# A change to a kernel

A Trainium2 kernel in raw Bass. Each change is traced through the code before it is run; then its result is given, and at the end why.

## The inputs

The reference program's inputs, by name, type and shape:

~~~text
L0_attn_x: float32 [8, 1024, 128]
L0_attn_ln_w: float32 [128]
L0_attn_ln_b: float32 [128]
L0_attn_in_proj_w: float32 [128, 800]
L0_attn_conv_w: float32 [512, 4]
L0_attn_conv_b: float32 [512]
L0_attn_dt_bias: float32 [32]
L0_attn_A_log: float32 [32]
L0_attn_D_skip: float32 [32]
L0_attn_rms_w: float32 [256]
L0_attn_out_proj_w: float32 [256, 128]
L0_attn_mlp_w1: float32 [128, 512]
L0_attn_mlp_b1: float32 [512]
L0_attn_mlp_w2: float32 [512, 128]
L0_attn_mlp_b2: float32 [128]
L0_ffn_Wr: float32 [128, 8]
L0_ffn_br: float32 [8]
L0_ffn_W1: float32 [8, 128, 512]
L0_ffn_b1: float32 [8, 512]
L0_ffn_W2: float32 [8, 512, 128]
L0_ffn_b2: float32 [8, 128]
~~~

## The kernel

This version passes the check below. Parts that the changes do not touch are left out, as marked.

~~~python
from contextlib import ExitStack
import concourse.bass as bass
from concourse import mybir
F32 = mybir.dt.float32
BF16 = mybir.dt.bfloat16
I32 = mybir.dt.int32
U32 = mybir.dt.uint32
ALU = mybir.AluOpType
ACT = mybir.ActivationFunctionType
AX = mybir.AxisListType
P = 128
SEQS, LEN, D = 8, 1024, 128
STEPS = LEN // P
TILES = SEQS * STEPS
TOKENS = SEQS * LEN
# ... lines 16 to 20 left out
CHUNK = 64
# ... lines 22 to 25 left out
CAP = -(-12 * TOKENS // (10 * EXPERTS))
# ... lines 27 to 31 left out
FILLS = 2 * TOKENS // (8 * P)
ROWLEN = D + 2
STEEP = 2.0 ** 100
FAR = 65536.0
def need(eng, sem, t, back=0):
    value = t + 1 - back
    if not isinstance(value, int) or value > 0:
        eng.wait_ge(sem, value)
carrier = [None]
def need_apart(eng, sem, t, back=0):
    need(eng, sem, t, back)
# ... lines 43 to 60 left out
def build(nc, x, ln_w, ln_b, in_proj_w, conv_w, conv_b, dt_bias, A_log, D_skip, rms_w, out_proj_w,
          mlp_w1, mlp_b1, mlp_w2, mlp_b2, Wr, br, W1, b1, W2, b2, out):
    table = nc.dram_tensor("token_rows", (TOKENS, ROWLEN), F32, kind="Internal").ap()
    choice = nc.dram_tensor("choice_rows", (2 * TOKENS, D), F32, kind="Internal").ap()
    decays = nc.dram_tensor("decay_rows", (2, P, TILES * HEADS), F32, kind="Internal").ap()
    with ExitStack() as ctx:
        ctx.enter_context(nc.allow_non_contiguous_dma(reason="columns of a few hundred biases, one element a partition"))
        def sb(name, shape, dt=F32):
            return ctx.enter_context(nc.sbuf_tensor(name, shape, dt))
        stage_sems = []
        carrier[0] = nc.alloc_semaphore(name="carrier")
        def sem(name):
            s = nc.alloc_semaphore(name=name)
            stage_sems.append(s)
            return s
# ... lines 76 to 83 left out
        eps = sb("eps", [P, 1])
        steep = sb("steep", [1, 1], I32)
        zrow = sb("zrow", [P, 8 * D])
# ... lines 87 to 92 left out
        b2row = sb("b2row", [P, D])
# ... lines 94 to 99 left out
        w_out = sb("w_out", [P, 2, D])
        w_m1 = sb("w_m1", [P, FF])
        w_m2 = sb("w_m2", [P, NF, D])
        w_r = sb("w_r", [P, EXPERTS])
        mean = sb("mean", [P, TILES])
        rstd = sb("rstd", [P, TILES])
        ssq = sb("ssq", [P, TILES])
        token_of, choice_of = (sb(n, [P, COLS], U32) for n in ("token_of", "choice_of"))
        is_other, is_first = (sb(n, [P, COLS]) for n in ("is_other", "is_first"))
        logits = sb("logits", [P, TILES, EXPERTS])
        arena = sb("arena", [P, 72 * XBLK])
        xT = arena[:, :].rearrange("p (t c) -> p t c", c=XBLK)
        x1 = arena[:, 0:TILES * D].rearrange("p (t d) -> p t d", d=D)
        arena2 = sb("arena2", [P, TILES * ROWLEN])
        dec = arena2[:, 0:4 * TILES * HEADS].rearrange("p (f t h) -> p f t h", f=4, h=HEADS)
        pre, post, gapA, gapB = (dec[:, f] for f in range(4))
        rows = arena2[:, :].rearrange("p (t c) -> p t c", c=ROWLEN)
        arena3 = sb("arena3", [P, TILES * D])
        proj = arena3[:, :].rearrange("p (t d) -> p t d", d=D)
        tmp = arena3[:, :].rearrange("p (f t h) -> p f t h", f=4, h=HEADS)
        dt, da, tail, work = (tmp[:, f] for f in range(4))
        mv = sb("moments", [P, TILES, 2])
        with ExitStack() as st:
            st.callback(stage_over)
            def sbt(name, shape, dt=F32):
                return st.enter_context(nc.sbuf_tensor(name, shape, dt))
            def pst(name, shape):
                return st.enter_context(nc.psum_tensor(name, shape, F32))
            ONACT = 2
            QUARTERS = STEPS // 2
            QT = TILES // QUARTERS
# ... lines 131 to 133 left out
            xall = sbt("n_x", [P, TILES, D])
            hn = sbt("n_hn", [P, 2, SEQS, D])
            hc = sbt("n_hc", [P, SEQS - ONACT, D])
            stats = sbt("n_stats", [P, TILES, 6])
            sd2, scale2, sd1, shift2 = (sbt("n_" + n, [P, TILES]) for n in ("sd2", "scale2", "sd1", "shift2"))
# ... lines 139 to 141 left out
            wo = sbt("n_wo", [P, 2, D])
# ... lines 143 to 150 left out
            s_x = [sem(f"n_x{g}") for g in range(STEPS)]
            (loaded, s_first, s_zrow, s_mask, s_ident, s_ones, s_masks, s_eps, s_stat, s_agg, s_root, s_sc, s_sh, s_hna, s_hc, s_hnp,
             s_turn, s_aff, s_halo, s_raw, s_raws, s_back, s_rawr, s_min, s_exp, s_ln, s_a, s_neg, s_dt, s_da, s_pc, s_post, s_pre,
             s_pg, s_gap, s_fin, s_all, s_fold) = (
                 sem("n_" + n) for n in (
                     "loaded", "first", "zrow", "mask", "ident", "ones", "masks", "eps", "stat", "agg", "root", "sc", "sh", "hna", "hc",
# ... lines 157 to 159 left out
            block = st.enter_context(nc.Block())
            def group(g):
                return slice(SEQS * g, SEQS * (g + 1))
# ... lines 163 to 167 left out
            def _(sp):
                for g in range(STEPS):
                    sp.dma_start(xall[:, group(g), :], x_v[g]).then_inc(s_x[g], 16)
# ... lines 171 to 183 left out
                assert len(loads) == LOADS
                for dst, src in loads:
                    sp.dma_start(dst, src).then_inc(loaded, 16)
                zeros = choice.rearrange("(n p r) d -> n p (r d)", p=P, r=8)
                sp.wait_ge(s_zrow, 1)
                for n in range(2 * TOKENS // (8 * P)):
                    sp.dma_start(zeros[n], zrow[:, :]).then_inc(filled, 16)
                sp.wait_ge(loaded, 16 * LOADS)
                need(sp, s_dt, QUARTERS - 1)
                sp.dma_start(decays[0], flat_all(dt)).then_inc(spilled, 16)
                need(sp, s_da, QUARTERS - 1)
                sp.dma_start(decays[1], flat_all(da)).then_inc(spilled, 16)
            @block.gpsimd
            def _(g_):
                g_.memset(ones[:, :], 1.0).then_inc(s_ones, 1)
                g_.memset(eps[:, :], EPS).then_inc(s_eps, 1)
# ... lines 200 to 205 left out
                g_.memset(xT[:, 0:SEQS, 0:HALO], 0.0).then_inc(s_halo, 1)
                n = 6
                g_.wait_ge(s_mask, n)
                def keep(ap, base, step, chan, cmp=ALU.is_ge, fill=0.0):
                    nonlocal n
                    g_.affine_select(out=ap, in_=ap, compare_op=cmp, fill=fill, base=base,
                                     pattern=[[step, ap.shape[-1]]], channel_multiplier=chan).then_inc(s_mask, 1)
# ... lines 213 to 216 left out
                for q in range(4):
                    part = centre[:, 32 * q:32 * q + 32]
                    if q % 2:
                        keep(part, 32 * q, 1, -1)
                        keep(part, -32 * q, 0, 1)
                    else:
                        keep(part, -32 * q - 1, -1, 1)
                        keep(part, 32 * q + 31, 0, -1)
                g_.sem_inc(s_masks, 1)
                def apply(g):
                    t = slice(SEQS * g + ONACT, SEQS * (g + 1))
                    wide = [P, SEQS - ONACT, D]
# ... lines 229 to 234 left out
                    g_.tensor_tensor(hn[:, g % 2, ONACT:SEQS, :], hc[:, :, :], scale2[:, t].unsqueeze(2).broadcast_to(wide),
# ... lines 236 to 239 left out
                for g in range(STEPS):
# ... lines 241 to 243 left out
                for c in range(P // CHUNK):
                    part = causal[:, CHUNK * c:CHUNK * (c + 1)]
                    keep(part, CHUNK * c, 1, -1)
                    keep(part, -CHUNK * c, 0, 1)
                halo(STEPS - 3)
                halo(STEPS - 2)
            @block.tensor
            def _(pe):
# ... lines 252 to 254 left out
                def turn(g):
# ... lines 256 to 258 left out
                    for b in range(SEQS):
# ... lines 260 to 275 left out
                def sums(q):
                    need(pe, s_da, q)
                    if q >= 2:
                        need(pe, s_aff, STEPS - 1)
                    pe.matmul(pC[q], centre[:, :], flat(da, q), start=True, stop=True).then_inc(s_pc, 1)
                def gaps(h):
                    c0, c1, c2 = 2 * QC * h, 2 * QC * h + QC, 2 * QC * h + 2 * QC
                    da_all = flat_all(da)
                    def rows_of(r, a0, a1, bank, at, first):
                        r = slice(32 * r, 32 * (r + 1))
# ... lines 286 to 305 left out
                for g in range(STEPS):
# ... lines 307 to 323 left out
            def _(a):
# ... lines 325 to 329 left out
                assert len(first) == FIRST
# ... lines 331 to 333 left out
                a.activation(warm[:, :], eps[:, :], ACT.Sqrt, bias=eps2[:, 0:1])
                def root(g):
                    need(a, s_agg, g)
                    a.activation(sd2[:, group(g)], mv[:, group(g), 1], ACT.Sqrt, bias=eps2[:, 0:1], scale=1.0 + EPS).then_inc(s_root, 1)
                def apply(g):
                    need(a, s_sh, g)
                    need(a, s_turn, g, 2)
                    for b in range(ONACT):
                        t = SEQS * g + b
                        i = a.activation(hn[:, g % 2, b, :], xall[:, t, :], ACT.Identity, bias=shift2[:, t:t + 1], scale=scale2[:, t:t + 1])
                    i.then_inc(s_hna, 1)
                def affine(g):
                    need(a, s_turn, g)
                    for h in range(2):
                        t = SEQS * g + 4 * h
                        i = a.activation(xT[:, t:t + 4, HALO:XBLK], pT[g % 2][:, h, :].rearrange("p (t c) -> p t c", c=P),
                                         ACT.Identity, bias=lnb[:, 0:1], scale=lnw[:, 0:1])
# ... lines 351 to 358 left out
                def ln(q):
                    need(a, s_exp, q)
                    a.activation(flat(work, q), flat(work, q), ACT.Ln, bias=1.0).then_inc(s_ln, 1)
                def powers(q):
                    need(a, s_pc, q)
                    a.activation(flat(pre, q), pC[q], ACT.Exp, scale=-1.0).then_inc(s_pre, 1)
                    a.activation(flat(post, q), pC[q], ACT.Exp).then_inc(s_post, 1)
                for g in range(STEPS):
# ... lines 367 to 375 left out
                apply(STEPS - 1)
                affine(STEPS - 2)
                kept(QUARTERS - 2)
                a.activation(sd1[:, :], mv[:, :, 1], ACT.Sqrt, bias=eps[:, 0:1]).then_inc(s_root, 1)
# ... lines 380 to 382 left out
                affine(STEPS - 1)
# ... lines 384 to 395 left out
            def _(v):
                def statistics(g):
                    v.wait_ge(s_x[g], 16)
                    for b in range(SEQS):
                        i = v.bn_stats(stats[:, SEQS * g + b, :], xall[:, SEQS * g + b, :])
                    i.then_inc(s_stat, 1)
                def moments(g):
                    need(v, s_stat, g)
                    for b in range(SEQS):
                        i = v.bn_aggr(mv[:, SEQS * g + b, :], stats[:, SEQS * g + b, :])
                    i.then_inc(s_agg, 1)
                def invert(g):
                    need(v, s_root, g)
                    v.reciprocal(scale2[:, group(g)], sd2[:, group(g)]).then_inc(s_sc, 1)
                def shift(g):
                    need(v, s_sc, g)
                    need(v, s_agg, g)
                    v.scalar_tensor_tensor(out=shift2[:, group(g)], in0=mv[:, group(g), 0], scalar=-1.0, in1=scale2[:, group(g)],
                                           op0=ALU.mult, op1=ALU.mult).then_inc(s_sh, 1)
# ... lines 415 to 432 left out
                for g in range(STEPS):
# ... lines 434 to 437 left out
                    if g >= 1:
                        shift(g - 1)
# ... lines 440 to 444 left out
                invert(STEPS - 1)
                shift(STEPS - 1)
# ... lines 447 to 449 left out
                need(v, s_root, STEPS)
                v.reciprocal(rstd[:, :], sd1[:, :]).then_inc(s_all, 1)
# ... lines 452 to 465 left out
        with ExitStack() as st:
            st.callback(stage_over)
            G2 = 2
            PAIRS = TILES // G2
            W = G2 * P
            WI = G2 * INNER
            BACK = SEQS // G2
            def sbt(name, shape, dt=F32):
                return st.enter_context(nc.sbuf_tensor(name, shape, dt))
            def pst(name, shape=[P, 512]):
                return st.enter_context(nc.psum_tensor(name, shape, F32))
# ... lines 477 to 484 left out
            state = sbt("s_state", [P, SEQS, INNER])
# ... lines 486 to 501 left out
            (s_z0, s_ptx, s_ptb, s_xt, s_bt, s_bs, s_cs, s_pg, s_gm, s_xa, s_dx, s_ps, s_sa, s_ua, s_sb, s_st, s_py, s_y1,
             s_y2, s_pz, s_zs, s_yg, s_sq, s_pyt, s_yt, s_po, s_o) = (sem("s_" + n) for n in (
                 "zero", "ptx", "ptb", "xt", "bt", "bs", "cs", "pg", "gm", "xa", "dx", "ps", "sa", "ua", "sb", "st", "py", "y1",
                 "y2", "pz", "zs", "yg", "sq", "pyt", "yt", "po", "o"))
            s_u, s_tap0, s_tap1, s_tap2, s_tap3 = ([sem(f"s_{n}{m}") for m in range(4)] for n in ("u", "ta", "tb", "tc", "td"))
            s_tap = [s_tap0, s_tap1, s_tap2, s_tap3]
            s_far, s_ext, s_inv, s_all, s_row = (sem("s_" + n) for n in ("far", "ext", "inv", "all", "row"))
            block = st.enter_context(nc.Block())
# ... lines 510 to 526 left out
            def _(sp):
                sp.sem_inc(carrier[0], 1)
            @block.gpsimd
            def _(g):
                def carry_a(p):
                    need(g, s_py, p, 3)
                    need(g, s_ua, p, 3)
                    need(g, s_st, p, BACK)
                    g.tensor_tensor(heads(sa[:, p % 3, :]), heads(mine(p)), spread(gapA, p), ALU.mult).then_inc(s_sa, 1)
                def scale(p):
# ... lines 537 to 555 left out
                staged([(1, carry_a), (1, scale), (3, gated), (1, skip)])
            @block.tensor
            def _(pe):
# ... lines 559 to 581 left out
                def gram(p):
# ... lines 583 to 585 left out
                    for t in range(G2):
                        r = slice(P * t, P * (t + 1))
# ... lines 588 to 594 left out
                def states(p):
                    need(pe, s_bt, p)
                    need(pe, s_xa, p)
                    need(pe, s_st, p, 1)
                    for t in range(G2):
                        for c in range(2):
                            r = slice(CHUNK * c, CHUNK * (c + 1))
# ... lines 602 to 604 left out
                def outputs(p):
                    need(pe, s_gm, p)
                    need(pe, s_y1, p, 1)
                    for t in range(G2):
                        n = slice(INNER * t, INNER * (t + 1))
# ... lines 610 to 613 left out
                    for t in range(G2):
                        n = slice(INNER * t, INNER * (t + 1))
                        for c, carried in enumerate((sa[:, p % 3, n], sB[:, p % 2, n])):
                            r = slice(CHUNK * c, CHUNK * (c + 1))
# ... lines 618 to 639 left out
            def _(a):
                def first_tap(m):
                    def stage(p):
# ... lines 643 to 650 left out
                        a.activation(by_tile(cv[:, p % 2, m, :]), columns(m)[:, :, 0:P], ACT.Identity,
                                     bias=tap_b[:, m:m + 1], scale=tap_w[:, m, 0:1]).then_inc(s_tap[0][m], 1)
# ... lines 653 to 691 left out
            def _(v):
# ... lines 693 to 714 left out
                def add_b(p):
                    need(v, s_sb, p)
                    v.tensor_tensor(mine(p), sB[:, p % 2, :], pS[1][:, 0:WI], ALU.add).then_inc(s_st, 1)
# ... lines 718 to 721 left out
                def extremes_of(p):
                    if 4 <= p < 12:
                        k = p - 4
                        part = post[:, TILES // 4 * (k // 2):TILES // 4 * (k // 2 + 1), :].rearrange("p t h -> p (t h)")
                        v.tensor_reduce(extremes[:, 4 * (k % 2) + k // 2:4 * (k % 2) + k // 2 + 1], part, AX.X,
# ... lines 727 to 731 left out
                    if p == 15:
                        v.wait_ge(s_ext, 2)
                        v.reciprocal(inverse[:, :], extreme[:, 1:2]).then_inc(s_inv, 1)
# ... lines 735 to 746 left out
        with nc.If(is_steep > 0):
            with ExitStack() as st:
                st.callback(stage_over)
                def sbt(name, shape, dt=F32):
                    return st.enter_context(nc.sbuf_tensor(name, shape, dt))
                def pst(name, shape=[P, 512]):
                    return st.enter_context(nc.psum_tensor(name, shape, F32))
# ... lines 754 to 762 left out
                state = sbt("g_state", [P, SEQS, INNER])
# ... lines 764 to 766 left out
                (s_masks, s_const, s_done, s_u, s_tap, s_xs, s_b, s_c, s_z, s_pz, s_ptr, s_xt, s_bt, s_da, s_sums, s_exp, s_pg,
                 s_g, s_xd, s_xr, s_dx, s_ud, s_pd, s_ed, s_w, s_py, s_pi, s_ps, s_dec, s_ya, s_yb, s_yc, s_yg, s_pyt, s_yt,
                 s_po) = (sem("g_" + n) for n in (
                     "masks", "const", "done", "u", "tap", "xs", "b", "c", "z", "pz", "ptr", "xt", "bt", "da", "sums", "exp", "pg",
                     "g", "xd", "xr", "dx", "ud", "pd", "ed", "w", "py", "pi", "ps", "dec", "ya", "yb", "yc", "yg", "pyt", "yt",
                     "po"))
                s_dts = sem("g_dts")
                block = st.enter_context(nc.Block())
# ... lines 775 to 783 left out
                def _(sp):
                    sp.wait_ge(spilled, 32)
                    sp.dma_start(dts.rearrange("p t h -> p (t h)"), decays[0]).then_inc(s_dts, 16)
                    sp.dma_start(das.rearrange("p t h -> p (t h)"), decays[1]).then_inc(s_dts, 16)
# ... lines 788 to 797 left out
                def _(pe):
                    pe.wait_ge(s_masks, 4)
                    with pe.Fori(0, TILES) as t:
# ... lines 801 to 830 left out
                        pe.matmul(pS[:, 0:INNER], cs[:, :], at_tile(state, t & (SEQS - 1)), start=True, stop=True).then_inc(s_pi, 1)
# ... lines 832 to 843 left out
                def _(a):
                    with a.Fori(0, TILES) as t:
                        need(a, s_u, t)
                        for m in range(4):
                            i = a.activation(cv[:, m, :], pU[m // 2][:, XBLK * (m % 2):XBLK * (m % 2) + P], ACT.Identity,
                                             bias=tap_b[:, m:m + 1], scale=tap_w[:, m, 0:1])
# ... lines 850 to 871 left out
                def _(v):
# ... lines 873 to 877 left out
                    with v.Fori(0, TILES) as t:
# ... lines 879 to 910 left out
                        mine = at_tile(state, t & (SEQS - 1))
# ... lines 912 to 915 left out
        with ExitStack() as st:
            st.callback(stage_over)
            NB, G = 4, 2
            GROUPS, N = TILES // G, G * P
            def sbt(name, shape, dt=F32):
                return st.enter_context(nc.sbuf_tensor(name, shape, dt))
            def pst(name, shape=[P, 512]):
                return st.enter_context(nc.psum_tensor(name, shape, F32))
            root_y, sd_y, minus_m, mr = (sbt("m_" + n, [P, TILES]) for n in ("rooty", "sdy", "mm", "mr"))
            res = sbt("m_res", [P, NB, G, D])
            h0 = sbt("m_h0", [P, NB, G, D])
            h0b = sbt("m_h0b", [P, 8, G, D])
            stats = sbt("m_stats", [P, 3, NB, G, 6])
            mv = sbt("m_mv", [P, 3, NB, G, 2])
            sd = sbt("m_sd", [P, 3, NB, G])
            rs = sbt("m_rs", [P, 3, NB, G])
            hn = sbt("m_hn", [P, NB, G, D])
            hT = sbt("m_hT", [P, NB, N])
            h1 = sbt("m_h1", [P, NB, NF, N])
            at = sbt("m_at", [P, NB, G, D])
            un = sbt("m_un", [P, NB, G, D])
            xl = sbt("m_xl", [P, NB, G, D])
# ... lines 938 to 941 left out
            s_x = [sem(f"m_x{k}") for k in range(2)]
            (s_r, s_res, s_h0, s_h0b, s_pT, s_hT, s_ph, s_h1a, s_h1b, s_pm, s_at, s_un, s_x1, s_xl, s_keep, s_px, s_xlT, s_pl,
             s_lg, s_hn, s_extra) = (sem("m_" + n) for n in (
                 "r", "res", "h0", "h0b", "pT", "hT", "ph", "h1a", "h1b", "pm", "at", "un", "xone", "xl", "keep", "px",
                 "xlT", "pl", "lg", "hn", "extra"))
            s_ph2 = sem("m_ph2")
            s_extra2 = sem("m_extra2")
            s_st = [sem(f"m_st{i}") for i in range(3)]
            s_var = [sem(f"m_var{i}") for i in range(3)]
            s_sd = [sem(f"m_sd{i}") for i in range(3)]
            s_rs = [sem(f"m_rs{i}") for i in range(3)]
            x_v = x.rearrange("b (s p) d -> s p b d", p=P)
            block = st.enter_context(nc.Block())
            def skewed8(eng, stages):
                skewed(eng, GROUPS, 8, 16, stages)
            @block.sync
            def _(sp):
                for k in range(2):
                    sp.dma_start(rows[:, bass.ds(SEQS * k, SEQS), 0:D], x_v[k]).then_inc(s_x[k], 16)
                with sp.Fori(1, STEPS // 2) as j:
                    for k in range(2):
                        sp.wait_ge(s_x[k], 16 * j)
                        sp.dma_start(rows[:, bass.ds(2 * SEQS * j + SEQS * k, SEQS), 0:D],
# ... lines 965 to 968 left out
            def _(g_):
                def residual_bias(g, m):
                    need_apart(g_, s_h0, g)
                    need_apart(g_, s_at, g, 8)
                    g_.tensor_tensor(h0b[:, m], h0[:, m % NB], b2row[:, :].unsqueeze(1).broadcast_to([P, G, D]), ALU.add).then_inc(s_h0b, 1)
                def add_x(g, m):
                    need_apart(g_, s_un, g)
                    g_.tensor_tensor(tiles(x1, g), rows[:, bass.ds(G * g, G), 0:D], un[:, m % NB], ALU.add).then_inc(s_x1, 1)
                def keep(g, m):
                    need_apart(g_, s_xl, g)
                    g_.tensor_copy(rows[:, bass.ds(G * g, G), 0:D], xl[:, m % NB]).then_inc(s_keep, 1)
# ... lines 980 to 984 left out
            def _(a):
                def root(n):
                    def stage(g, m):
                        k = m % NB
                        need(a, s_var[n], g)
                        need(a, s_rs[n], g, NB)
                        a.activation(sd[:, n, k], mv[:, n, k, :, 1], ACT.Sqrt, bias=eps[:, 0:1]).then_inc(s_sd[n], 1)
                    return stage
                def centre_x(g, m):
                    a.wait_ge(s_x[m // 4], 16 * (g // 8 + 1) if isinstance(g, int) else 16 * ((g - m) >> 3) + 16)
                    need(a, s_h0, g, NB)
                    for i in range(G):
                        t = bass.ds(G * g + i, 1)
                        ins = a.activation(res[:, m % NB, i, :], rows[:, t, 0:D].rearrange("p a d -> p (a d)"), ACT.Identity, bias=minus_m[:, t], scale=rstd[:, t])
                    ins.then_inc(s_res, 1)
                def turned(g, m):
                    need(a, s_pT, g)
                    need(a, s_ph, g, NB)
                    a.activation(hT[:, m % NB, :], pT[:, 0:N], ACT.Identity, bias=lnb[:, 0:1], scale=lnw[:, 0:1]).then_inc(s_hT, 1)
                def relus(g, m):
                    need(a, s_pm, g, NB)
                    for half_, (ready, done) in enumerate(((s_ph, s_h1a), (s_ph2, s_h1b))):
                        need(a, ready, g)
                        for c in range(2 * half_, 2 * half_ + 2):
                            ins = a.activation(h1[:, m % NB, c, :], pH[half_][:, N * (c % 2):N * (c % 2 + 1)], ACT.Relu,
                                               bias=b1_col[:, c:c + 1])
# ... lines 1011 to 1015 left out
                a.activation(sd_y[:, :], ssq[:, :], ACT.Sqrt, bias=eps[:, 0:1], scale=1.0 / INNER).then_inc(s_extra2, 1)
# ... lines 1017 to 1019 left out
            def _(v):
                def x1_of(g):
                    return lambda i: x1[:, bass.ds(G * g + i, 1), :].rearrange("p a d -> p (a d)")
                def statistics(n, of):
                    def stage(g, m):
                        need(v, s_rs[n], g, NB)
                        need(v, (s_h0, s_at, s_x1)[n], g)
                        for i in range(G):
                            ins = v.bn_stats(stats[:, n, m % NB, i, :], of(g, m % NB)(i))
                        ins.then_inc(s_st[n], 1)
                    return stage
                def moments(n):
                    def stage(g, m):
                        need_apart(v, s_st[n], g)
                        for i in range(G):
                            ins = v.bn_aggr(mv[:, n, m % NB, i, :], stats[:, n, m % NB, i, :])
                        ins.then_inc(s_var[n], 1)
                    return stage
                def normed(n, dst, src, k, done):
                    for i in range(G):
                        ins = v.tensor_scalar(dst[:, k, i, :], src(i), mv[:, n, k, i, 0:1], rs[:, n, k, i:i + 1],
# ... lines 1041 to 1058 left out
                def apply0(g, m):
                    need(v, s_rs[0], g)
# ... lines 1061 to 1067 left out
                def apply1(g, m):
                    need(v, s_rs[1], g)
                    need(v, s_x1, g, NB)
                    normed(1, un, of_at(g, m % NB), m % NB, s_un)
                def apply2(g, m):
                    need(v, s_rs[2], g)
# ... lines 1074 to 1080 left out
                def invert(n):
                    def stage(g, m):
                        need(v, s_sd[n], g)
                        v.reciprocal(rs[:, n, m % NB], sd[:, n, m % NB]).then_inc(s_rs[n], 1)
                    return stage
                v.wait_ge(s_extra2, 1)
                v.reciprocal(root_y[:, :], sd_y[:, :]).then_inc(s_r, 1)
# ... lines 1088 to 1129 left out
        with ExitStack() as st:
            st.callback(stage_over)
            def sbt(name, shape, dt=F32):
                return st.enter_context(nc.sbuf_tensor(name, shape, dt))
            def pst(name, shape=[P, 512]):
                return st.enter_context(nc.psum_tensor(name, shape, F32))
            E = EXPERTS
            pr, eq, w, gt_, f1, f2, gates, selq = (sbt("r_" + n, [P, TILES, E]) for n in (
                "pr", "eq", "w", "gt", "f1", "f2", "gates", "selq"))
            rev = sbt("r_rev", [P, E])
            mx, sm, m1, m2, wm = (sbt("r_" + n, [P, TILES]) for n in ("mx", "sm", "m1", "m2", "wm"))
            slot, part_i = (sbt("r_" + n, [P, TILES], I32) for n in ("slot", "part"))
            col_of, lane_of, high = (sbt("r_" + n, [P, 2 * TILES, 2], BF16) for n in ("col", "lane", "high"))
# ... lines 1143 to 1145 left out
            SETS = 2 * TILES // SET
# ... lines 1147 to 1151 left out
            s_hot, s_mm, s_rows = sem("r_hot"), sem("r_mm"), sem("r_rows")
            s_here, s_high, s_low, s_bits = (sem("r_" + n) for n in ("here", "high", "low", "bits"))
# ... lines 1154 to 1168 left out
            s_c, s_v, s_ex, s_exp, s_q, s_pg, s_tot, s_end, s_off, s_pos, s_pi, s_go = (
                sem("r_" + n) for n in ("c", "v", "ex", "exp", "q", "pg", "tot", "end", "off", "pos", "pi", "go"))
            s_digit, s_cand, s_later, s_found, s_cnt_v, s_cnt_a, s_hi, s_low_i, s_lo, s_fine, s_half = (
                sem("r_" + n) for n in ("digit", "cand", "later", "found", "cnt_v", "cnt_a", "hi", "low_i", "lo", "fine", "half_"))
            LOW = 7
            COARSE, FINE = 10, 4
            ROUNDS = COARSE + FINE
            unit = [1.0] * COARSE + [2.0 ** -LOW] * FINE
            step = [5.0 ** (COARSE - 1 - i) for i in range(COARSE)] + [5.0 ** (FINE - 1 - i) * 2.0 ** -LOW for i in range(FINE)]
            start_of = [(step[i], 2 * step[i], unit[i] / 2 - 3 * step[i], unit[i] / 2 - 4 * step[i]) for i in range(ROUNDS)]
            starts = sbt("r_starts", [P, ROUNDS, 4])
            moves = sbt("r_moves", [P, ROUNDS, 4])
            block = st.enter_context(nc.Block())
# ... lines 1182 to 1195 left out
            def over_e(ap):
                return ap.unsqueeze(2).broadcast_to([P, TILES, E])
# ... lines 1198 to 1200 left out
            def _(g):
# ... lines 1202 to 1204 left out
                for c in range(2):
                    g.iota(high[:, TILES * c:TILES * (c + 1), :], [[1, STEPS], [STEPS, SEQS], [0, 2]], base=1 + TILES * c, channel_multiplier=0,
# ... lines 1207 to 1228 left out
                for i in range(ROUNDS):
                    for o in range(4):
                        g.memset(starts[:, i, o:o + 1], start_of[i][o])
                    g.memset(moves[:, i, 0:2], step[i])
                    ins = g.memset(moves[:, i, 2:4], -step[i])
                ins.then_inc(s_bits, 1)
            @block.sync
            def _(sp):
                rows_d = table.rearrange("(b s p) c -> s p b c", s=STEPS, p=P)
                sp.wait_ge(s_go, 2)
                for step in range(STEPS):
                    sp.dma_start(rows_d[step], rows[:, SEQS * step:SEQS * (step + 1), :]).then_inc(s_rows, 16)
                sp.wait_ge(s_rows, 16 * STEPS)
            @block.scalar
            def _(a):
# ... lines 1244 to 1246 left out
                a.activation(lo[:, :], lo_i[:, :], ACT.Copy, scale=2.0 ** -LOW).then_inc(s_lo, 1)
                def counted_above(i):
# ... lines 1249 to 1251 left out
                    for o in range(2):
                        ins = a.activation(signs[:, o, :], src[:, :], ACT.Sign, bias=cand[:, 2 + o:3 + o], accum_out=cnt_a[:, o:o + 1])
# ... lines 1254 to 1256 left out
                def low_digit(j, k):
# ... lines 1258 to 1260 left out
                    a.activation(digits[:, k, :, 1, :], here[:, k], ACT.Identity, scale=own[:, 0:1]).then_inc(s_low, 1)
# ... lines 1262 to 1294 left out
            def _(v):
# ... lines 1296 to 1300 left out
                def best(src, top, first, weight):
                    link(v.tensor_reduce(top, src, AX.X, ALU.max))
                    link(v.tensor_tensor(eq[:, :, :], src, over_e(top), ALU.is_equal))
                    link(v.tensor_tensor(w[:, :, :], eq[:, :, :], rev[:, :].unsqueeze(1).broadcast_to([P, TILES, E]), ALU.mult))
# ... lines 1305 to 1311 left out
                link(v.reciprocal(mx[:, :], sm[:, :]))
# ... lines 1313 to 1322 left out
                v.tensor_copy(rows[:, :, D], m1[:, :]).then_inc(s_go, 1)
                v.tensor_copy(rows[:, :, D + 1], m2[:, :]).then_inc(s_go, 1)
# ... lines 1325 to 1406 left out
                for c, f in enumerate((f1, f2)):
# ... lines 1408 to 1411 left out
                    link(v.tensor_copy(lane_of[:, TILES * c:TILES * (c + 1), :], part_i[:, :].unsqueeze(2).broadcast_to([P, TILES, 2])))
                    link(v.tensor_scalar(part_i[:, :], slot[:, :], 7, None, ALU.logical_shift_right))
                    link(v.tensor_copy(col_of[:, TILES * c:TILES * (c + 1), :], part_i[:, :].unsqueeze(2).broadcast_to([P, TILES, 2])))
                def mark(j, k):
                    i = 4 * j + k
                    need(v, s_low, i, 4)
                    v.tensor_tensor(paired(here[:, k]), counted(cols, COLS), twice(col_of, i, COLS), ALU.is_equal).then_inc(s_here, 1)
                    need(v, s_mm, i, 4)
                    v.tensor_tensor(paired(hot[:, k]), counted(lanes, P), twice(lane_of, i, P), ALU.is_equal).then_inc(s_hot, 1)
                    need(v, s_here, i)
                    v.tensor_tensor(paired(digits[:, k, :, 0, :]), paired(here[:, k]), twice(high, i, COLS), ALU.mult).then_inc(s_high, 1)
                sets(v, mark)
                v.wait_ge(s_mm, SETS)
                link(v.tensor_copy(acc[:, :, :].rearrange("p d c -> p (d c)"), pL[:, 0:2 * COLS]))
                link(v.scalar_tensor_tensor(out=vals[:, :], in0=acc[:, 0, :], scalar=float(P), in1=acc[:, 1, :],
                                            op0=ALU.mult, op1=ALU.add))
                link(v.tensor_scalar(vals[:, :], vals[:, :], -float(P), None, ALU.add))
                link(v.tensor_scalar(vacant[:, :], acc[:, 0, :], 0.0, FAR + P, ALU.is_equal, ALU.mult))
                link(v.tensor_scalar(is_other[:, :], vals[:, :], float(TOKENS), None, ALU.is_ge))
                link(v.tensor_scalar(is_first[:, :], is_other[:, :], -1.0, 1.0, ALU.mult, ALU.add))
                link(v.tensor_tensor(acc[:, 1, :], vals[:, :], vacant[:, :], ALU.add))
                link(v.tensor_copy(choice_of[:, :], acc[:, 1, :]))
                link(v.scalar_tensor_tensor(out=vals[:, :], in0=is_other[:, :], scalar=-float(TOKENS), in1=vals[:, :],
                                            op0=ALU.mult, op1=ALU.add))
                link(v.tensor_scalar(vals[:, :], vals[:, :], 0.0, None, ALU.max))
                link(v.tensor_copy(token_of[:, :], vals[:, :]))
        with ExitStack() as st:
            st.callback(stage_over)
            sizes = []
            for e in range(EXPERTS):
                sizes += (2, 4, 4) if e == 0 else (4, 4, 2) if e == EXPERTS - 1 else (4, 3, 3)
            TOTAL = len(sizes)
            STEP = TOTAL // EXPERTS
            starts = [sum(sizes[:n]) for n in range(TOTAL + 1)]
            assert starts[TOTAL] == COLS
            WIDE = 4
            RING = 8
            LAG = 5
            NR = EXPERTS * NF + EXPERTS
            def sbt(name, shape, dt=F32):
                return st.enter_context(nc.sbuf_tensor(name, shape, dt))
            def pst(name, shape=[P, 512]):
                return st.enter_context(nc.psum_tensor(name, shape, F32))
            xg = arena2[:, 0:RING * WIDE * ROWLEN].rearrange("p (k i c) -> p k i c", k=RING, c=ROWLEN)
            yo = arena3[:, 0:RING * WIDE * D].rearrange("p (k i d) -> p k i d", k=RING, d=D)
            g1, g2, gate = (sbt("e_" + n, [P, RING, WIDE]) for n in ("g1", "g2", "gate"))
            xgT = sbt("e_xgT", [P, 3, WIDE * P])
            hb = sbt("e_h", [P, 2, NF, WIDE * P])
            oT = sbt("e_oT", [P, 2, WIDE * P])
            we1 = sbt("e_w1", [P, 2, FF])
            we2 = sbt("e_w2", [P, 2, NF, D])
# ... lines 1463 to 1484 stand in the diff
                        if 0 <= i - lag < steps:
                            stage(i - lag)
            pT = [pst("e_pT0"), pst("e_pT1")]
            pH = [pst(f"e_pH{c}") for c in range(NF)]
            pO, pB = pst("e_pO"), pst("e_pB")
            s_we = [sem("e_we0"), sem("e_we1")]
            s_xg = [sem(f"e_xg{k}") for k in range(RING)]
            s_scat = [sem(f"e_scat{k}") for k in range(RING)]
            (s_rows, s_turned, s_bias, s_g1, s_g2, s_gate, s_pt, s_xgT, s_ph, s_h, s_po, s_o, s_pb, s_yo) = (
                sem("e_" + n) for n in ("rows", "turned", "bias", "g1", "g2", "gate", "pt", "xgT", "ph", "h", "po", "o", "pb", "yo"))
            block = st.enter_context(nc.Block())
            def staged(stages):
                in_turn(TOTAL, stages)
            def expert(n):
                return n // STEP
            def columns(n):
                return slice(starts[n], starts[n + 1])
            def blocks_upto(n):
                return sum(sizes[m] for m in range(n % RING, n + 1, RING))
            def arrived(eng, n):
                eng.wait_ge(s_xg[n % RING], 16 * blocks_upto(n))
            def weights(eng, n):
                eng.wait_ge(s_we[expert(n) % 2], 32 * (expert(n) // 2 + 1))
            @block.sync
            def _(sp):
                sp.dma_start(brows[0:EXPERTS * NF, :], b1.rearrange("e (c p) -> (e c) p", p=P)).then_inc(s_rows, 16)
                sp.dma_start(brows[EXPERTS * NF:NR, :], b2).then_inc(s_rows, 16)
                for e in range(EXPERTS):
                    if e >= 2:
                        need(sp, s_po, STEP * (e - 1) - 1)
                    sp.dma_start(we1[:, e % 2, :], W1[e]).then_inc(s_we[e % 2], 16)
                    sp.dma_start(we2[:, e % 2], W2[e].rearrange("(c p) d -> p c d", p=P)).then_inc(s_we[e % 2], 16)
# ... lines 1517 to 1527 stand in the diff
            def _(g):
                def fetch(n):
                    need(g, s_pt, n, RING)
                    need(g, s_g1, n, RING)
                    need(g, s_g2, n, RING)
                    for i in range(sizes[n]):
                        c = starts[n] + i
                        g.indirect_dma_start(xg[:, n % RING, i, :], None, table,
                                             bass.IndirectOffsetOnAxis(ap=token_of[:, c:c + 1], axis=0),
                                             bounds_check=TOKENS - 1, oob_is_err=False).then_inc(s_xg[n % RING], 16)
                def leave(n):
                    need(g, s_yo, n)
                    for i in range(sizes[n]):
                        c = starts[n] + i
                        g.indirect_dma_start(choice, bass.IndirectOffsetOnAxis(ap=choice_of[:, c:c + 1], axis=0),
                                             yo[:, n % RING, i, :], None, bounds_check=2 * TOKENS - 1,
                                             oob_is_err=False).then_inc(s_scat[n % RING], 16)
                g.wait_ge(filled, 16 * FILLS)
# ... lines 1546 to 1553 stand in the diff
                    arrived(pe, n)
                    need(pe, s_xgT, n, 2)
                    for i in range(sizes[n]):
                        ins = pe.transpose(pT[n % 2][:, P * i:P * (i + 1)], xg[:, n % RING, i, 0:D], ident[:, :])
                    ins.then_inc(s_pt, 1)
                def up(n):
                    weights(pe, n)
                    need(pe, s_xgT, n)
                    w = P * sizes[n]
                    for c in range(NF):
                        need(pe, s_h, NF * n + c, NF)
                        pe.matmul(pH[c][:, 0:w], we1[:, expert(n) % 2, P * c:P * (c + 1)], xgT[:, n % 3, 0:w],
                                  start=True, stop=True).then_inc(s_ph, 1)
                def down(n):
                    need(pe, s_h, NF * n + NF - 1)
                    need(pe, s_o, n, 1)
                    w = P * sizes[n]
                    for c in range(NF):
                        ins = pe.matmul(pO[:, 0:w], we2[:, expert(n) % 2, c, :], hb[:, n % 2, c, 0:w],
                                        start=(c == 0), stop=(c == NF - 1))
                    ins.then_inc(s_po, 1)
                def back(n):
                    need(pe, s_o, n)
                    need(pe, s_yo, n, 1)
                    for i in range(sizes[n]):
                        ins = pe.transpose(pB[:, P * i:P * (i + 1)], oT[:, n % 2, P * i:P * (i + 1)], ident[:, :])
                    ins.then_inc(s_pb, 1)
                pe.wait_ge(s_rows, 32)
                pe.transpose(pB[:, 0:NR], brows[:, :], ident[0:NR, 0:NR]).then_inc(s_turned, 1)
                pe.wait_ge(s_bias, 1)
                staged([(2, up), (3, down), (4, back), (0, turn)])
            @block.scalar
            def _(a):
                def silus(n):
                    need(a, s_po, n, 2)
                    w = P * sizes[n]
                    for c in range(NF):
                        f = NF * expert(n) + c
                        need(a, s_ph, NF * n + c)
                        a.activation(hb[:, n % 2, c, 0:w], pH[c][:, 0:w], ACT.Silu, bias=bcols[:, f:f + 1]).then_inc(s_h, 1)
                def outs(n):
                    need(a, s_po, n)
                    need(a, s_pb, n, 2)
                    w = P * sizes[n]
                    f = EXPERTS * NF + expert(n)
                    a.activation(oT[:, n % 2, 0:w], pO[:, 0:w], ACT.Identity, bias=bcols[:, f:f + 1]).then_inc(s_o, 1)
                a.wait_ge(s_turned, 1)
                a.activation(bcols[:, :], pB[:, 0:NR], ACT.Copy).then_inc(s_bias, 1)
                a.wait_ge(s_bias, 1)
# ... lines 1603 to 1613 stand in the diff
            def _(v):
                def gates_of(n):
                    k, w = n % RING, sizes[n]
                    arrived(v, n)
                    need(v, s_yo, n, RING)
                    v.tensor_tensor(g1[:, k, 0:w], xg[:, k, 0:w, D], is_first[:, columns(n)], ALU.mult).then_inc(s_g1, 1)
                    v.tensor_tensor(g2[:, k, 0:w], xg[:, k, 0:w, D + 1], is_other[:, columns(n)], ALU.mult).then_inc(s_g2, 1)
                    need(v, s_g1, n)
                    need(v, s_g2, n)
                    v.tensor_tensor(gate[:, k, 0:w], g1[:, k, 0:w], g2[:, k, 0:w], ALU.add).then_inc(s_gate, 1)
                def fetched(n):
                    need(v, s_pt, n)
                    need(v, s_ph, NF * n + NF - 1, 3 * NF)
                    v.tensor_copy(xgT[:, n % 3, 0:P * sizes[n]], pT[n % 2][:, 0:P * sizes[n]]).then_inc(s_xgT, 1)
                def results(n):
                    k, w = n % RING, sizes[n]
                    need(v, s_pb, n)
                    if n >= RING:
                        v.wait_ge(s_scat[k], 16 * blocks_upto(n - RING))
                    need(v, s_gate, n)
                    v.tensor_tensor(yo[:, k, 0:w, :], pB[:, 0:P * w].rearrange("p (i d) -> p i d", d=D),
                                    gate[:, k, 0:w].unsqueeze(2).broadcast_to([P, w, D]), ALU.mult).then_inc(s_yo, 1)
                staged([(4, results), (0, fetched), (0, gates_of)])
# ... lines 1637 to 1659 stand in the diff
        'L0_attn_mlp_b1', 'L0_attn_mlp_w2', 'L0_attn_mlp_b2', 'L0_ffn_Wr', 'L0_ffn_br', 'L0_ffn_W1', 'L0_ffn_b1',
        'L0_ffn_W2', 'L0_ffn_b2']
def kernel(**inputs):
    import numpy as _np
    import concourse.bacc as _bacc
    from concourse import mybir as _mybir
    from concourse.bass_utils import run_bass_kernel_spmd as _run
    nc = _bacc.Bacc("TRN2", target_bir_lowering=False, num_devices=1)
    arrays, args = {}, []
    for name in _INS:
        a = _np.ascontiguousarray(inputs[name])
        arrays[f"in_{name}_dram"] = a
        args.append(nc.dram_tensor(f"in_{name}_dram", a.shape, _mybir.dt.from_np(a.dtype), kind="ExternalInput").ap())
    args.append(nc.dram_tensor("out_0_dram", (SEQS, LEN, D), F32, kind="ExternalOutput").ap())
    build(nc, *args)
    r = _run(nc, [arrays], core_ids=[0])
    return r.results[0]["out_0_dram"]
~~~

## The check

Each version is built for the chip and then run in the instruction-level simulator with its race detector on. The run must end, and the outputs must be finite and agree with the reference within bounds. A version can fail by a data race, a semaphore race, a deadlock, NaN or inf, wrong values, a read of memory that it has not written, or a refusal by the build. The simulator fills memory that was never written with NaN and refuses most reads of bytes that still belong to an earlier tile. The race detector takes semaphore waits and drains, with what follows from them, as order. Queue order serves between TensorE's matmuls and transposes, except in the row-tile case below; on another engine it does not order a compute instruction's write after an earlier compute instruction's read, whatever the distance. It also counts as data races, when nothing orders them, two engines on one PSUM bank and 32-partition quadrant, reads included; two matmuls from different row tiles of one tiling mode into one bank and quadrant; and two Pool instructions in which different Q7 cores both read or both write the same 16 partitions, the cores being counted from each operand's start partition. A wait on an engine's compute instruction covers its earlier compute instructions. Most reads of SBUF or PSUM bytes last written under another tensor's name are refused, padding included.

## Change 1, to the kernel above

~~~diff
--- before.py
+++ after.py
@@ -1463,22 +1463,29 @@
             brows = sbt("e_brows", [NR, P])
             bcols = sbt("e_bcols", [P, NR])
             CG = 4
-            GROUPS = TILES // CG
-            ys = arena3[:, :].rearrange("p (g v d) -> p g v d", v=CG, d=D)
-            yb = arena2[:, 0:TILES * D].rearrange("p (g v d) -> p g v d", v=CG, d=D)
+            widths = [CG] * 14 + [2, 2, 2, 1, 1]
+            GROUPS = len(widths)
+            first_tile = [sum(widths[:g]) for g in range(GROUPS + 1)]
+            assert first_tile[GROUPS] == TILES
+            ys = arena3[:, :].rearrange("p (t d) -> p t d", d=D)
+            yb = arena2[:, 0:TILES * D].rearrange("p (t d) -> p t d", d=D)
             c_st = sbt("c_stats", [P, 2, CG, 6])
             c_mv = sbt("c_mv", [P, GROUPS, CG, 2])
             c_rs = sbt("c_rs", [P, GROUPS, CG])
             c_sd = sbt("c_sd", [P, GROUPS, CG])
             c_sh = sbt("c_shift", [P, GROUPS, CG])
+            c_nm = sbt("c_minus", [P, GROUPS, CG])
             s_in = [sem(f"c_in{g}") for g in range(GROUPS)]
-            (s_ys2, s_st, s_var, s_sd, s_rs, s_sh, s_yna, s_ot, s_out) = (
-                sem("c_" + n) for n in ("ys", "st", "var", "sd", "rs", "shift", "yna", "ot", "out"))
-            first_v = choice[0:TOKENS].rearrange("(u v s p) d -> s u p v d", v=CG, s=STEPS, p=P)
-            other_v = choice[TOKENS:2 * TOKENS].rearrange("(u v s p) d -> s u p v d", v=CG, s=STEPS, p=P)
-            out_v = out.rearrange("(u v) (s p) d -> s u p v d", v=CG, p=P)
+            (s_ys2, s_st, s_var, s_nm, s_sd, s_rs, s_sh, s_yna, s_ot, s_out) = (
+                sem("c_" + n) for n in ("ys", "st", "var", "minus", "sd", "rs", "shift", "yna", "ot", "out"))
+            first_v = choice[0:TOKENS].rearrange("(b s p) d -> s p b d", s=STEPS, p=P)
+            other_v = choice[TOKENS:2 * TOKENS].rearrange("(b s p) d -> s p b d", s=STEPS, p=P)
+            out_v = out.rearrange("b (s p) d -> s p b d", p=P)
+            def of_group(g):
+                return slice(first_tile[g], first_tile[g + 1])
             def part(v_, g):
-                return v_[g // 2, g % 2]
+                step, b = divmod(first_tile[g], SEQS)
+                return v_[step][:, b:b + widths[g], :]
             def in_turn(steps, stages):
                 for i in range(steps + max(lag for lag, _ in stages)):
                     for lag, stage in stages:
@@ -1517,11 +1524,11 @@
                 for n in range(TOTAL - RING, TOTAL):
                     sp.wait_ge(s_scat[n % RING], 16 * blocks_upto(n))
                 def load(g):
-                    sp.dma_start(ys[:, g], part(first_v, g)).then_inc(s_in[g], 16)
-                    sp.dma_start(yb[:, g], part(other_v, g)).then_inc(s_in[g], 16)
+                    sp.dma_start(ys[:, of_group(g)], part(first_v, g)).then_inc(s_in[g], 16)
+                    sp.dma_start(yb[:, of_group(g)], part(other_v, g)).then_inc(s_in[g], 16)
                 def store(g):
                     need(sp, s_ot, g)
-                    sp.dma_start(part(out_v, g), ys[:, g]).then_inc(s_out, 16)
+                    sp.dma_start(part(out_v, g), ys[:, of_group(g)]).then_inc(s_out, 16)
                 in_turn(GROUPS, [(0, load), (8, store)])
                 sp.wait_ge(s_out, 16 * GROUPS)
             @block.gpsimd
@@ -1546,8 +1553,15 @@
                 staged([(0, fetch), (LAG, leave)])
                 def both(n):
                     g.wait_ge(s_in[n], 32)
-                    g.tensor_tensor(ys[:, n], ys[:, n], yb[:, n], ALU.add).then_inc(s_ys2, 1)
-                in_turn(GROUPS, [(0, both)])
+                    g.tensor_tensor(ys[:, of_group(n)], ys[:, of_group(n)], yb[:, of_group(n)], ALU.add).then_inc(s_ys2, 1)
+                def minus_mean(n):
+                    need(g, s_var, n)
+                    g.tensor_scalar(c_nm[:, n, 0:widths[n]], c_mv[:, n, 0:widths[n], 0], -1.0, None, ALU.mult).then_inc(s_nm, 1)
+                def shift(n):
+                    need(g, s_nm, n)
+                    need(g, s_rs, n)
+                    g.tensor_tensor(c_sh[:, n, 0:widths[n]], c_nm[:, n, 0:widths[n]], c_rs[:, n, 0:widths[n]], ALU.mult).then_inc(s_sh, 1)
+                in_turn(GROUPS, [(1, shift), (0, both), (0, minus_mean)])
             @block.tensor
             def _(pe):
                 def turn(n):
@@ -1603,11 +1617,13 @@
                 staged([(2, silus), (3, outs)])
                 def rooted(g):
                     need(a, s_var, g)
-                    a.activation(c_sd[:, g, :], c_mv[:, g, :, 1], ACT.Sqrt, bias=eps[:, 0:1]).then_inc(s_sd, 1)
+                    w = widths[g]
+                    a.activation(c_sd[:, g, 0:w], c_mv[:, g, 0:w, 1], ACT.Sqrt, bias=eps[:, 0:1]).then_inc(s_sd, 1)
                 def normal(g):
                     need(a, s_sh, g)
-                    for i in range(CG):
-                        ins = a.activation(ys[:, g, i, :], ys[:, g, i, :], ACT.Identity, bias=c_sh[:, g, i:i + 1], scale=c_rs[:, g, i:i + 1])
+                    for i in range(widths[g]):
+                        t = first_tile[g] + i
+                        ins = a.activation(ys[:, t, :], ys[:, t, :], ACT.Identity, bias=c_sh[:, g, i:i + 1], scale=c_rs[:, g, i:i + 1])
                     ins.then_inc(s_yna, 1)
                 in_turn(GROUPS, [(0, rooted), (1, normal)])
             @block.vector
@@ -1637,23 +1653,20 @@
                 def moments(g):
                     need(v, s_var, g, 2)
                     need(v, s_ys2, g)
-                    for i in range(CG):
-                        ins = v.bn_stats(c_st[:, g % 2, i, :], ys[:, g, i, :])
+                    for i in range(widths[g]):
+                        ins = v.bn_stats(c_st[:, g % 2, i, :], ys[:, first_tile[g] + i, :])
                     ins.then_inc(s_st, 1)
                 def combined(g):
                     need(v, s_st, g)
-                    for i in range(CG):
+                    for i in range(widths[g]):
                         ins = v.bn_aggr(c_mv[:, g, i, :], c_st[:, g % 2, i, :])
                     ins.then_inc(s_var, 1)
                 def inverse(g):
                     need(v, s_sd, g)
-                    v.reciprocal(c_rs[:, g, :], c_sd[:, g, :]).then_inc(s_rs, 1)
-                    need(v, s_rs, g)
-                    v.scalar_tensor_tensor(out=c_sh[:, g, :], in0=c_mv[:, g, :, 0], scalar=-1.0, in1=c_rs[:, g, :],
-                                           op0=ALU.mult, op1=ALU.mult).then_inc(s_sh, 1)
+                    v.reciprocal(c_rs[:, g, 0:widths[g]], c_sd[:, g, 0:widths[g]]).then_inc(s_rs, 1)
                 def add_x1(g):
                     need(v, s_yna, g)
-                    v.tensor_tensor(ys[:, g], ys[:, g], x1[:, CG * g:CG * (g + 1), :], ALU.add).then_inc(s_ot, 1)
+                    v.tensor_tensor(ys[:, of_group(g)], ys[:, of_group(g)], x1[:, of_group(g), :], ALU.add).then_inc(s_ot, 1)
                 in_turn(GROUPS, [(0, moments), (1, inverse), (0, combined), (2, add_x1)])
 _INS = ['L0_attn_x', 'L0_attn_ln_w', 'L0_attn_ln_b', 'L0_attn_in_proj_w', 'L0_attn_conv_w', 'L0_attn_conv_b',
         'L0_attn_dt_bias', 'L0_attn_A_log', 'L0_attn_D_skip', 'L0_attn_rms_w', 'L0_attn_out_proj_w', 'L0_attn_mlp_w1',
~~~

### Trace

1. The hunks, in the diff's order.
 - Hunk 1: groups become `widths = [CG] * 14 + [2, 2, 2, 1, 1]`. `ys`/`yb` become tile views of `arena3`/`arena2`. `c_mv`, `c_rs`, `c_sd`, `c_sh` grow with `GROUPS`, and `c_nm` and `s_nm` are new. The DRAM views become `s p b d`, indexed by `part`.
 - Hunk 2 (sync): loads and stores use the new slices.
 - Hunk 3 (gpsimd): `both` is resliced, `minus_mean` and `shift` are added, and the order is `[(1, shift), (0, both), (0, minus_mean)]`.
 - Hunk 4 (scalar): `rooted` and `normal` use the varying widths.
 - Hunk 5 (vector): `moments`, `combined`, `inverse` and `add_x1` use the widths, and `inverse` loses the `c_sh` product and its `s_rs` wait.

2. Indices. The widths sum to 56 + 6 + 2 = 64, so the assertion on `TILES` holds, and `GROUPS` is 19. `first_tile` is 0, 4, ..., 52, 56, 58, 60, 62, 63, 64.
 - In `part`, group 0 gives divmod(0, 8) = (0, 0), batches 0:4.
 - Group 7 gives divmod(28, 8) = (3, 4), batches 4:8.
 - Group 14 gives (7, 0), batches 0:2.
 - Group 17 gives (7, 6), batch 6:7, and group 18 gives (7, 7), batch 7:8.
 No group crosses a step. `choice[0:TOKENS]` viewed as `(b s p) d -> s p b d` puts token b*1024 + s*128 + p at `[s, p, b]`. `out_v` agrees, and tile t = 8*s + b is the order in which the earlier stages write `x1` (through `x_v[k]` to `SEQS * k`). Addressing closes.

3. Space and semaphores. `c_mv` grows from 16*4*2*4 = 512 to 608 bytes; the three others from 256 to 304 each; `c_nm` adds 304. That is 96 + 144 + 304 = 544 bytes a partition, so no sum is called for. Semaphores rise by three `c_in` and one `c_minus`. The Trainium skill gives 256 per NeuronCore. The lines that define `stage_over` are left out, so the total cannot be formed, but this stage itself names 2 + 8 + 8 + 14 + 19 + 10 = 61 in the printed lines.

4. Sync. `load(g)` puts two increments of 16 on `s_in[g]`, and `both` waits for 32. The sum of both DMAs is the only value that reaches 32, so the shared semaphore is sound. Loads overwrite `arena3` and `arena2` only after `sp.wait_ge(s_scat[n % RING], 16 * blocks_upto(n))` for the last eight blocks. A scatter follows `need(g, s_yo, n)`, and `results` waits on `s_pb` and `s_gate`, which follow the readers of `xg`. `in_turn(GROUPS, [(0, load), (8, store)])`: at trip 8, `load(8)` is issued, then `store(0)` waits `s_ot >= 1`. Loads 0 to 8 are out by then, so groups 0 to 8 need nothing further from sync.

5. Operand legality. `minus_mean` reads `c_mv[:, n, 0:w, 0]` and writes `c_nm`; `shift` multiplies `c_nm` by `c_rs` into `c_sh`. All are fp32 in SBUF, so the rule that GpSimd has no PSUM access is not touched. Writers come first: `bn_aggr` writes `c_mv` before `s_var`, `reciprocal` writes `c_rs` before `s_rs`, and `c_nm` is written before `s_nm`. Only columns 0:w are read, and the same columns are written. The same-engine read of `c_nm` has `need(g, s_nm, n)`. Data ordering closes.

6. Does the new Pool order let every wait be met? `in_turn` calls the stages of a trip in list order. Unrolled, the streams are:
 - Pool trip 0: `both(0)`, `minus_mean(0)`. Trip 1: `shift(0)`, `both(1)`, `minus_mean(1)`.
 - DVE trip 0: `moments(0)`, `combined(0)`. Trip 1: `moments(1)`, `inverse(0)`, `combined(1)`. Trip 2: `moments(2)`, `inverse(1)`, `combined(2)`, `add_x1(0)`.
 - ACT trip 0: `rooted(0)`. Trip 1: `rooted(1)`, `normal(0)`.

7. Running trip 0. Pool `both(0)` passes `s_in[0] >= 32` and makes `s_ys2` 1. DVE `moments(0)` waits `s_ys2 >= 1`, passes, and makes `s_st` 1. `combined(0)` waits `s_st >= 1` and makes `s_var` 1. Pool `minus_mean(0)` waits `s_var >= 1`, passes, and makes `s_nm` 1. ACT `rooted(0)` waits `s_var >= 1` and makes `s_sd` 1. Trip 0 finishes on all three.

8. Running trip 1. Pool reaches `shift(0)` first: `need(g, s_nm, n)` is met with 1, and `need(g, s_rs, n)` needs `s_rs >= 1`. The only increment of `s_rs` is in `inverse`. On DVE, `inverse(0)` stands after `moments(1)`. In `moments(1)`, `need(v, s_var, g, 2)` asks for 1 + 1 - 2 = 0 and emits no wait, but `need(v, s_ys2, g)` asks for `s_ys2 >= 2`. The second increment of `s_ys2` comes from `both(1)`, which stands on Pool after `shift(0)`.
 So Pool waits on `s_rs` for DVE, and DVE waits on `s_ys2` for Pool. `s_ys2` stays 1 and `s_rs` stays 0.

9. Can anything break this cycle? Each engine runs its own instruction stream in order, and the Trainium skill describes the VectorE and GpSimd queues as strict FIFO, so `inverse(0)` cannot pass the blocked `moments(1)`, nor `both(1)` the blocked `shift(0)`. No other line in this stage increments `s_ys2` or `s_rs`; every use stands in the diff. ACT holds at `rooted(1)` for `s_var >= 2`, which comes only from `combined(1)` behind the same DVE block. Sync holds at `store(0)` for `s_ot`. The cycle is closed.

10. Was the removed code free of it? Before, Pool ran only `both`, which waits on nothing but `s_in`, so `s_ys2` ran ahead of DVE. The `c_sh` product stood on DVE behind its own `s_rs` wait. The new order puts a DVE result ahead of the next `both`, while DVE takes `moments(i)` ahead of `inverse(i - 1)`. Even `minus_mean(0)` ahead of `both(1)` only delays; it is `shift(0)` that closes the ring.

11. Remaining places. `c_st[:, g % 2]` reuse is guarded by `need(v, s_var, g, 2)`. `normal` waits `s_sh`, whose producer waited on `s_rs`, covering `c_rs`, and `add_x1` waits `s_yna`. In-place writes of `ys` by ACT come after `moments(g)` through `s_st`, `s_var`, `s_nm` and `s_sh`. None of these yields an earlier fault.

12. Weighing. Indices, shapes, operands and data order hold as printed. The wait cycle between `shift(0)` on Pool and `moments(1)` on DVE is met on every schedule at the second group of the combining tail. The forecast is a run that stops in a deadlock.

Verdict before the run: it deadlocks (chance of passing: 2 in 100).

### Result

The version deadlocked.

~~~text
DeadlockException: Deadlock detected!
simulate(): machine quiescent with 29 timeline(s) still parked — deadlock:
  core 0 I-10622: parked on SemWait { wait: SyncWait { sync_type: semaphore, id: 130, ant_name: Some("c_ot"), wait_mode: sem_ge_imm, wait_value: Some(1), wait_reg: None }, receive_overhead_ns: 0 }
  core 0 I-11241: parked on SemWait { wait: SyncWait { sync_type: semaphore, id: 127, ant_name: Some("c_rs"), wait_mode: sem_ge_imm, wait_value: Some(1), wait_reg: None }, receive_overhead_ns: 35 }
  core 0 I-12297: parked on SemWait { wait: SyncWait { sync_type: semaphore, id: 124, ant_name: Some("c_var"), wait_mode: sem_ge_imm, wait_value: Some(2), wait_reg: None }, receive_overhead_ns: 8 }
[cut]
~~~

## Trying a fix

Step 8 found this ring. The printed `c_rs` wait for 1 is Pool in `shift(0)`; the `c_ot` 1 and `c_var` 2 waits are the sync and ACT waits of step 9. The DVE wait lies in the cut. `both(1)` must precede `shift(0)`.

~~~diff
--- before.py
+++ after.py
@@ -1562,5 +1562,5 @@
                     need(g, s_rs, n)
                     g.tensor_tensor(c_sh[:, n, 0:widths[n]], c_nm[:, n, 0:widths[n]], c_rs[:, n, 0:widths[n]], ALU.mult).then_inc(s_sh, 1)
-                in_turn(GROUPS, [(1, shift), (0, both), (0, minus_mean)])
+                in_turn(GROUPS, [(0, both), (1, shift), (0, minus_mean)])
             @block.tensor
             def _(pe):
~~~

At trip i, `both(i)` waits only for its loads, so `moments(i)` runs, then `inverse(i - 1)` raises `s_rs` and releases `shift(i - 1)`. `combined(i)` then releases `minus_mean(i)`. `normal` and `add_x1` follow, and the last `shift(18)` needs only `inverse(18)`. Data waits, space and semaphore count stay as they are. The remaining risk is a race or wrong value in the new tail that the deadlock hid; none shows in the printed lines. Chance of passing: 93 in 100.

The patched version passed the check.

The run confirms that the new Pool order ends the deadlock and shows no fault behind it; it was not made on a chip. The patch cures the fault and gives up only `shift(i - 1)` standing ahead of `both(i)`. "`both(1)` must precede `shift(0)`" is too strong: `inverse` ahead of `moments` would also break the ring. "needs only `inverse(18)`" omits `need(g, s_nm, n)`, met by `minus_mean(18)`.

## Why change 1 failed

The deciding rule is each engine's in-order instruction stream: an engine blocked at a wait issues nothing that stands behind it. The Trainium skill, in its page on the PSUM, gives strict FIFO queues for VectorE and GpSimd. Before the change, Pool ran only `both` in this combining tail, which waits for nothing but `s_in`.

On a chip. A chip would hang on the same semaphore waits; that is not run.

The trace in hindsight. The forecast was right, and by the real cause. Steps 8 and 9 decided it, and they hold. Recounted: the widths sum to 64, there are 19 groups, growth is 544 bytes, and 61 semaphores are named. Step 3 left the semaphore total open because lines are left out; the patched version, which keeps the new groups, buffers and semaphores, settles that they fit and that the addressing of step 2 is right in the simulator.

To carry over. When work moves from one engine to another in a software-pipelined loop, unroll the stage lists of all engines in the chain, over more trips than the largest lag, and check that no stage waits, directly or through other engines, for a result that is issued behind a wait on something later in this engine's own stream.
